# A change to a kernel

A Trainium2 kernel in raw Bass. Each change is traced through the code before it is run; then its result is given, and at the end why.

## The inputs

From the reference program:

~~~python
kernel_name = 'mk_rec_standalone_d1_rec_r8_a6f00c'
_drawn_inputs = setup_inputs
def setup_inputs(seed: int=0):
    np.random.seed(seed)
    _w = jnp.asarray
    def _rec_inputs():
        import jax
        import jax.numpy as jnp
        _rk = jax.random.key(seed)
        r_sequence_ids = jax.random.randint(jax.random.fold_in(_rk, 1), (1024, 200), 35, 109962, jnp.int32)
        return r_sequence_ids
    r_sequence_ids = _rec_inputs()
    def _L0_rec_setup():
        import jax, jax.numpy as jnp
        import numpy as np
        N_ITEMS = 12500
        HIDDEN = 512
        BATCH = 64
        SEQ = 200
        key = jax.random.key(seed)
        k1, k2, k3 = jax.random.split(key, 3)
        sequence_ids = jax.random.randint(k1, (BATCH, SEQ), 0, 13750, dtype=jnp.int64 if jax.config.jax_enable_x64 else jnp.int32)
        emb_table = jax.random.normal(k2, (N_ITEMS, HIDDEN), dtype=jnp.float32) * 0.02
        proj_w = jax.random.normal(k3, (HIDDEN, N_ITEMS), dtype=jnp.float32) * 0.02
        proj_b = jnp.zeros((N_ITEMS,), dtype=jnp.float32)
        return {'sequence_ids': sequence_ids, 'emb_table': emb_table, 'proj_w': proj_w, 'proj_b': proj_b}
    _L0_rec_all = _L0_rec_setup()
    _L0_rec_in = {k: v for k, v in _L0_rec_all.items() if k in ('emb_table', 'proj_w', 'proj_b')}
    del _L0_rec_all
    return {'r_sequence_ids': r_sequence_ids, 'L0_rec_emb_table': _L0_rec_in['emb_table'], 'L0_rec_proj_w': _L0_rec_in['proj_w'], 'L0_rec_proj_b': _L0_rec_in['proj_b']}
def setup_inputs(seed=0):
    import zlib
    import numpy as np
    out = dict(_drawn_inputs(seed))
    spreads = {'L0_rec_proj_b': (0.0, 0.1)}
    factors = {'L0_rec_emb_table': 2.918, 'L0_rec_proj_w': 2.914}
    for name, (base, spread) in spreads.items():
        noise = np.random.default_rng([zlib.crc32(name.encode()), seed]).standard_normal(out[name].shape)
        drawn = base * np.exp(spread * noise) if base else spread * noise
        out[name] = jnp.asarray(drawn.astype(out[name].dtype))
    for name, factor in factors.items():
        out[name] = (out[name] * factor).astype(out[name].dtype)
    return out
~~~

## The kernel

This version passes the check below. Parts that the changes do not touch are left out, as marked.

~~~python
import concourse.bass as bass
from concourse import mybir
from contextlib import ExitStack
def mean_embedding_projection(nc, ids, table, proj, bias, out, FAST=26,
                              JOIN=(0, 10, 14, 17, 20, 22, 24, 26)):
    F32, F32R, BF16 = mybir.dt.float32, mybir.dt.float32r, mybir.dt.bfloat16
    I32, U32 = mybir.dt.int32, mybir.dt.uint32
    ALU, ACT, AX = mybir.AluOpType, mybir.ActivationFunctionType, mybir.AxisListType
    P = 128
    USERS, SEQ = ids.shape
    ITEMS, HID = table.shape
    TILES = USERS // P
    K = HID // P
    TOP = 8
    BW = 500
    NB = ITEMS // BW
    BACK = 1
    TURNS = TOP // BACK
    ROUNDS = 5
    SORTED = ROUNDS * TOP
    REST = SORTED - FAST
    REST_AT = 14
    LISTED = -(-FAST // TOP) * TOP
    RAW, SPLIT, BIAS, ROWS, PLACED, BANKS = 2, 5, 4, 12, 2, 6
    CH = 2
    ON_PE, DIAGS = ((0, FAST), (18, FAST), (24, FAST)), 4
    RAW_MORE, MORE_LOADS = 2, 16
    ACT_TILES, BOTH_TILES = 1, 5
    PART_AT = (0, 32, 64)
    BIAS_ROWS = PART_AT[-1] + NB
    COLS = FAST * TILES
    GROUP, STAGE = 1, 11
    AGAIN = LISTED - FAST
    MORE = -(-(SEQ - FAST) // TOP)
    KEY_OPS = 4
    SORT_OPS = KEY_OPS + 2 * ROUNDS
    SORT_NEXT, SELECT_NEXT = (1, 5, 9, 13, 17), 19
    TURN_AHEAD, MEAN_AHEAD, REST_AHEAD, SUM_AHEAD = 1, 3, 3, 3
    RAW_AT = TILES * (SEQ + -(-(SEQ - FAST) // TOP))
    VALUES, PLACE, TOTALS, BEFORE = P, P + REST, 2 * P, 2 * P + 2 * TILES
    assert NB * BW == ITEMS and FAST % CH == 0 and ROWS % CH == 0 and STAGE * GROUP * BW >= TILES * SEQ
    assert len(SORT_NEXT) == ROUNDS and PLACE < TOTALS
    assert NB <= PART_AT[1] and BIAS_ROWS <= P
    start = [max(0, q - (SPLIT - 1)) if t else 0 for t, q in enumerate(JOIN)]
    LOADS = start[-1] + NB
    steps = []
    for q in range(LOADS):
        for t in range(1, TILES):
            if JOIN[t] == q:
                steps += [(x, t, 1) for x in range(start[t], q)]
# ... lines 51 to 53 left out
    UNITS = len(units)
# ... lines 55 to 57 left out
    joined = [min(r for r, (_, x) in enumerate(units) if x == t) for t in range(TILES)]
    stores, at = [], 0
    for q, first, n in steps:
# ... lines 61 to 69 left out
    by_pe = [j in pe_columns[t] for t in range(TILES) for j in range(FAST)]
# ... lines 71 to 73 left out
    GATHER_LEAD = 5
    LATE_LOAD, REST_FIRST_AT = 7, 18
    def column_due(c):
        t, j = divmod(c, FAST)
        if by_pe[c]:
            return joined[t] - 2
        begin, end = joined[t - 1] - 2 if t > 1 else 0, joined[t] - SUM_AHEAD
        return begin + (end - begin) * j // (dve_last[t] - FAST * t)
    ONCE = RAW + RAW_MORE
    raw_slot = [q if q <= ONCE else (q - 1) % ONCE if q < MORE_LOADS else q % RAW for q in range(LOADS)]
    raw_turn = [sum(raw_slot[x] == raw_slot[q] for x in range(q + 1)) for q in range(LOADS)]
    raw_last = [max((x for x in range(q) if raw_slot[x] == raw_slot[q]), default=None) for q in range(LOADS)]
    assert MORE_LOADS < JOIN[TILES // 2] and RAW_AT + BW <= (STAGE - K) * BW
    split_due = [None] * SPLIT + [min(last_unit[q - SPLIT] + 1, first_unit[q] - 1) for q in range(SPLIT, LOADS)]
    w_view = proj.rearrange("(k p) n -> p k n", p=P)
    out_view = out.rearrange("(m p) n -> p m n", p=P)
    ids_view = ids.rearrange("(m p) s -> p m s", p=P)
    bias_view = bias.rearrange("(b n) -> b n", n=BW)
    ctx = ExitStack()
    with ctx:
        def sb(name, shape, dt):
            return ctx.enter_context(nc.sbuf_tensor(name, shape, dt))
        def sem(name):
            return ctx.enter_context(nc.semaphore(name))
        ids_sb = sb("ids_sb", [P, TILES, SEQ], I32)
        shift = sb("shift", [P, SEQ], F32)
        key = sb("key", [P, SEQ], F32)
        top = sb("top", [P, TILES, SORTED], F32)
        index = sb("index", [P, TILES, SORTED], U32)
        count = sb("count", [P, TILES], F32)
# ... lines 104 to 115 left out
        before = sb("before", [P, TILES], F32)
# ... lines 117 to 125 left out
        bias_parts = sb("bias_parts", [BIAS_ROWS, BW], BF16)
        pick = sb("pick", [BIAS_ROWS, NB], BF16)
        placed = sb("placed", [P, PLACED, P], F32)
        rank = sb("rank", [P, 1], F32)
        chosen = sb("chosen", [P, REST], F32)
        value = sb("value", [P, 1], F32)
        rest_index = sb("rest_index", [P, TILES], U32)
        rest_rows = sb("rest_rows", [P, HID], F32)
        rest_mean = sb("rest_mean", [P, HID], F32)
        rows = sb("rows", [P, ROWS, HID], F32)
        mean = sb("mean", [P, HID], F32)
        ident = sb("ident", [P, P], F32)
        with ExitStack() as over_means:
            raw_more = []
            for part in ("hi", "lo"):
                over_means.enter_context(nc.sbuf_tensor(f"before_raw_{part}", [P, TILES // 2, K * P], F32))
                raw_more.append(over_means.enter_context(nc.sbuf_tensor(f"raw_at_{part}", [P, K, BW], F32)))
                over_means.enter_context(nc.sbuf_tensor(f"behind_raw_{part}", [P, TILES // 2 * K * P - K * BW], F32))
        mean_hi = sb("mean_hi", [P, TILES, K * P], F32R)
        mean_lo = sb("mean_lo", [P, TILES, K * P], F32R)
        fb_key = sb("fb_key", [P, SEQ + AGAIN], F32)
        fb_top = sb("fb_top", [P, TOP], F32)
        fb_index = sb("fb_index", [P, TOP], U32)
        fb_rows = sb("fb_rows", [P, BACK, HID], F32)
        w_raw = sb("w_raw", [P, RAW, K, BW], F32)
        with ExitStack() as over_halves:
            last_halves = []
            for part in ("hi", "lo"):
                over_halves.enter_context(nc.sbuf_tensor(f"before_diags_{part}", [P, SPLIT - 1, K, BW], F32))
                last_halves.append(over_halves.enter_context(nc.sbuf_tensor(f"diags_at_{part}", [P, K * BW], F32)))
        w_hi = sb("w_hi", [P, SPLIT, K, BW], F32R)
        w_lo = sb("w_lo", [P, SPLIT, K, BW], F32R)
        bias_sb = sb("bias_sb", [P, BIAS, BW], F32)
        stage = sb("stage", [P, STAGE, GROUP, BW], F32)
        slot_row = diag[:, 0].bitcast(I32)
        first_diags = [half[:, P * i:P * (i + 1)] for half in last_halves for i in range(K * BW // P)]
        start_area = stage[:].rearrange("p g m n -> p (g m n)")
        valid = start_area[:, 0:TILES * SEQ].rearrange("p (t s) -> p t s", t=TILES)
        over = start_area[:, TILES * SEQ:TILES * (SEQ + MORE)].rearrange("p (t r) -> p t r", t=TILES)
        raw_once = start_area[:, (STAGE - K) * BW:].rearrange("p (k n) -> p k n", k=K)
        bias_raw = start_area[0:BIAS_ROWS, RAW_AT:RAW_AT + BW]
        acc = ctx.enter_context(nc.psum_tensor("acc", [P, BANKS, 512], F32))
        turned = ctx.enter_context(nc.psum_tensor("turned", [P, K * P], F32))
        sums = ctx.enter_context(nc.psum_tensor("sums", [P, HID], F32))
        overs = sums[0:1]
        first_list = acc[:, BANKS - 1]
        s_ids0 = sem("first_ids_loaded")
        s_ids = sem("ids_loaded")
# ... lines 174 to 194 left out
        s_added = sem("columns_added_by_tensor")
        s_summed = sem("columns_summed")
        s_cleared = sem("sums_cleared")
        s_mean = sem("means_ready")
        s_turned = sem("means_turned")
        s_mean_hi = sem("mean_hi_ready")
        s_mean_lo = sem("mean_lo_ready")
# ... lines 202 to 211 left out
        s_moved_by_act = sem("banks_freed_by_act")
        s_moved_by_dve = sem("banks_freed_by_dve")
        s_masks = sem("masks_ready")
        s_diag = sem("diagonals_ready")
        s_bias_zero = sem("bias_rows_zeroed")
        s_bias_raw = sem("bias_rows_loaded")
        s_bias_hi = sem("bias_high_ready")
        s_bias_parts = sem("bias_split_steps")
        s_pick = sem("pick_steps")
        s_stored = [sem(f"stored{i}") for i in range(STAGE)]
        block = ctx.enter_context(nc.Block())
        def further(engine, t):
            return engine.value_load(need[0:1, t + TILES:t + TILES + 1], min_val=0, max_val=MORE)
        def further_before(engine, t):
            return engine.value_load(need[0:1, t:t + 1], min_val=0, max_val=MORE * TILES)
        def wait_moved(engine, r):
            engine.wait_ge(s_moved_by_act if by_act[r] else s_moved_by_dve, nth_moved[r] + 1)
        def wait_used(engine, c):
            engine.wait_ge(s_added if by_pe[c] else s_summed, nth[c] + 1)
        def raw(q):
            if raw_slot[q] == ONCE:
                return raw_once
            return w_raw[:, raw_slot[q]] if raw_slot[q] < RAW else raw_more[raw_slot[q] - RAW][:]
        def diagonal_of(c):
            return first_diags[c] if c < FAST else diag[:, nth[c] % DIAGS]
        def list_of(t):
            return turned if t else first_list
        @block.sync
        def _(sp):
            def load_w(q):
                if raw_last[q] is not None:
                    sp.wait_ge(s_w_lo, raw_last[q] + 1)
                sp.dma_start(raw(q), w_view[:, :, bass.ts(q % NB, BW)]).then_inc(s_raw[raw_slot[q]], 16)
            def load_bias(i):
                if i >= BIAS:
                    wait_moved(sp, late_last[i - BIAS])
                sp.dma_start(bias_sb[:, i % BIAS], bias_view[late[i] % NB:late[i] % NB + 1].to_broadcast([P, BW])).then_inc(
                    s_bias[i % BIAS], 16)
            def store(g):
                r, q, first, n = stores[g]
                wait_moved(sp, r + n - 1)
                sp.dma_start(out_view[:, first:first + n, bass.ts(q % NB, BW)],
                             stage[:, g % STAGE, 0:n]).then_inc(s_stored[g % STAGE], 16)
            sp.dma_start(ids_sb[:, 0], ids_view[:, 0]).then_inc(s_ids0, 16)
            sp.dma_start(ids_sb[:, 1:], ids_view[:, 1:]).then_inc(s_ids, 16)
            for q in range(RAW):
                load_w(q)
            sp.wait_ge(s_bias_zero, 1)
            for at in PART_AT:
                sp.dma_start(bias_raw[at:at + NB], bias_view).then_inc(s_bias_raw, 16)
            first_loads = [q for q in range(LOADS) if raw_last[q] is None or raw_last[q] < SPLIT]
            for q in first_loads[RAW:]:
                if q == LATE_LOAD:
                    sp.wait_ge(s_rows[(FAST - 1) % ROWS], 16 * ((FAST - 1) // ROWS + 1))
                load_w(q)
                if q == ONCE:
                    for i in range(BIAS):
                        load_bias(i)
            sp.wait_ge(s_bias_parts, 3)
            for r in range(UNITS):
                for g in range(len(stores)):
                    if stores[g][0] + stores[g][3] - 1 == r:
                        store(g)
                for q in range(len(first_loads), LOADS):
                    if split_due[raw_last[q]] == r:
                        load_w(q)
                for i in range(BIAS, len(late)):
                    if r == late_last[i - BIAS]:
                        load_bias(i)
            for i in range(STAGE):
                sp.wait_ge(s_stored[i], 16 * len(range(i, len(stores), STAGE)))
        @block.gpsimd
        def _(pool):
            def alone():
                pool.sem_inc(s_pool_passed, 1)
            pool.memset(ident[:], 0.0).then_inc(s_ident, 1)
            pool.wait_ge(s_ident, 1)
            pool.affine_select(out=ident[:], in_=ident[:], compare_op=ALU.not_equal, fill=1.0, base=0,
                               pattern=[[-1, P]], channel_multiplier=1).then_inc(s_ident, 1)
            pool.iota(limit[:], pattern=[[TOP, MORE]], base=FAST, channel_multiplier=0).then_inc(s_ident, 1)
            pool.iota(slot_row, pattern=[[1, P]], base=0, channel_multiplier=0).then_inc(s_ident, 1)
            pool.iota(slot_col[:], pattern=[[1, 1]], base=0, channel_multiplier=1).then_inc(s_ident, 1)
            pool.memset(ones_b[:], 1.0).then_inc(s_ident, 1)
            pool.wait_ge(s_ident, 6)
            pool.affine_select(out=earlier[:], in_=ones_b[:], compare_op=ALU.is_ge, fill=0.0, base=-1,
                               pattern=[[1, P]], channel_multiplier=-1).then_inc(s_ident, 1)
            def gather(dst, column):
                return pool.indirect_dma_start(
                    out=dst, out_offset=None, in_=table,
                    in_offset=bass.IndirectOffsetOnAxis(ap=column, axis=0),
                    bounds_check=ITEMS - 1, oob_is_err=False)
            for t in range(TILES):
                for j in range(FAST):
                    c = FAST * t + j
                    if j == REST_AT:
                        pool.wait_ge(s_rest_index, t + 1)
                        if t:
                            pool.wait_ge(s_rest, t)
                        else:
                            pool.wait_ge(s_rest_zeroed, 1)
                        alone()
                        gather(rest_rows[:], rest_index[:, t:t + 1]).then_inc(s_rest_rows, 16)
                    if j % TOP == 0:
                        pool.wait_ge(s_index, ROUNDS * t + j // TOP + 1)
                    if c % CH == 0:
                        if c < ROWS:
                            pool.wait_ge(s_zeroed, c // CH + 1)
                        else:
                            wait_used(pool, c - ROWS + CH - 1)
                        if t > 1 and column_due(c) > GATHER_LEAD:
                            wait_moved(pool, column_due(c) - GATHER_LEAD - 1)
                        alone()
                    elif j % TOP == 0:
                        alone()
                    gather(rows[:, c % ROWS], index[:, t, j:j + 1]).then_inc(s_rows[c % ROWS], 16)
                pool.wait_ge(s_need, 1)
                rounds = further(pool, t)
                with pool.If(rounds > 0):
                    rounds_before = further_before(pool, t)
                    with pool.Fori(0, rounds) as r:
                        for turn in range(TURNS):
                            pool.wait_ge(s_fb_go, TURNS * (rounds_before + r) + (turn + 1))
                            alone()
                            for c in range(BACK):
                                gather(fb_rows[:, c], fb_index[:, BACK * turn + c:BACK * turn + c + 1]).then_inc(
                                    s_fb_rows, 16)
        @block.scalar
        def _(act):
            def clear(g):
                nc.scalar.activation(rows[:, CH * g:CH * (g + 1)].rearrange("p c d -> p (c d)"),
                                     zero[:, 0:1].to_broadcast([P, CH * HID]), ACT.Copy).then_inc(s_zeroed, 1)
            def diagonal(c):
                if nth[c] >= len(pe_columns[0]) + DIAGS:
                    act.wait_ge(s_added, nth[c] - DIAGS + 1)
                t, j = divmod(c, FAST)
                nc.scalar.activation(diagonal_of(c), ident[:], ACT.Copy, scale=mask[:, t, j:j + 1]).then_inc(s_diag, 1)
            def move_out(r):
                g = max(x for x in range(len(stores)) if stores[x][0] <= r)
                if r == stores[g][0] and g >= STAGE:
                    act.wait_ge(s_stored[g % STAGE], 16 * (g // STAGE))
                act.wait_ge(s_product, r + 1)
                nc.scalar.activation(stage[:, g % STAGE, r - stores[g][0]], acc[:, r % BANKS, 0:BW],
                                     ACT.Copy).then_inc(s_moved_by_act, 1)
            def w_high(q):
                if q >= SPLIT:
                    act.wait_ge(s_product, last_unit[q - SPLIT] + 1)
                if q == SPLIT - 1:
                    act.wait_ge(s_added, len(pe_columns[0]))
                act.wait_ge(s_raw[raw_slot[q]], 16 * raw_turn[q])
                nc.scalar.activation(w_hi[:, q % SPLIT], raw(q), ACT.Copy).then_inc(s_w_hi, 1)
            def mean_high(t):
                act.wait_ge(s_turned, t + 1)
                if t == TILES // 2:
                    act.wait_ge(s_w_lo, MORE_LOADS)
                nc.scalar.activation(mean_hi[:, t], turned[:], ACT.Copy).then_inc(s_mean_hi, 1)
            def place(t):
                act.wait_ge(s_rest_index, t + 1)
                nc.scalar.activation(placed[:, t % PLACED], list_of(t)[:, 0:P], ACT.Copy).then_inc(s_placed, 1)
            def rest_share(t):
                if t < len(ON_PE):
                    act.wait_ge(s_added, sum(len(x) for x in pe_columns[0:t + 1]))
                act.wait_ge(s_rest, t + 1)
                nc.scalar.activation(rest_mean[:], turned[:], ACT.Copy,
                                     scale=inv_count[:, t:t + 1]).then_inc(s_rest_mean, 1)
            act.wait_ge(s_const, 1)
            for g in range(ROWS // CH):
                clear(g)
            nc.scalar.activation(rest_rows[:], zero[:, 0:1].to_broadcast([P, HID]), ACT.Copy).then_inc(s_rest_zeroed, 1)
            w_high(0)
            act.wait_ge(s_masks, 2)
            for c in pe_columns[0][0:8]:
                diagonal(c)
            w_high(1)
            act.wait_ge(s_bias_raw, 16 * len(PART_AT))
            nc.scalar.activation(bias_parts[:], bias_raw, ACT.Copy).then_inc(s_bias_hi, 1)
            for c in pe_columns[0][8:]:
                diagonal(c)
# ... lines 389 to 393 left out
            for r in range(UNITS):
# ... lines 395 to 398 left out
                for t in range(1, TILES):
                    if r + (2 if t < len(ON_PE) else REST_AHEAD) == joined[t]:
                        rest_share(t)
                for c in range(FAST, COLS):
                    if by_pe[c] and column_due(c) == r + 1:
                        diagonal(c)
                for q in range(SPLIT, LOADS):
                    if split_due[q] == r:
                        w_high(q)
                if by_act[r]:
                    move_out(r)
        @block.vector
        def _(dve):
            def alone():
                dve.sem_inc(s_dve_passed, 1)
            def keys(dst, t, step, at):
                dve.tensor_scalar(shift[:], ids_sb[:, t], 0.0, float(ITEMS), ALU.is_lt, ALU.mult).then_inc(step, 1)
                dve.wait_ge(step, at + 1)
                dve.tensor_tensor(dst, shift[:], ids_sb[:, t], ALU.add).then_inc(step, 1)
                dve.wait_ge(step, at + 2)
                dve.tensor_scalar(dst, dst, 0.0, -1.0, ALU.max, ALU.mult).then_inc(step, 1)
                dve.wait_ge(step, at + 3)
                dve.tensor_scalar(dst, dst, float(ITEMS), 0.0, ALU.add, ALU.max).then_inc(step, 1)
                dve.wait_ge(step, at + 4)
            def sort(t, r):
                at = SORT_OPS * t
                if r == 0:
                    keys(key[:], t, s_sort, at)
                eight = top[:, t, TOP * r:TOP * (r + 1)]
                dve.max(eight, key[:]).then_inc(s_sort, 1)
                dve.wait_ge(s_sort, at + KEY_OPS + 2 * r + 1)
                dve.tensor_scalar(index[:, t, TOP * r:TOP * (r + 1)], eight, -1.0, float(ITEMS),
                                  ALU.mult, ALU.add).then_inc(s_index, 1)
                dve.match_replace(key[:], eight, key[:], -1.0).then_inc(s_sort, 1)
                dve.wait_ge(s_sort, at + KEY_OPS + 2 * r + 2)
            def add_further(t):
                rounds = further(dve, t)
                with dve.If(rounds > 0):
# ... lines 437 to 439 left out
                    for r in range(LISTED // TOP):
                        dve.max(fb_top[:], fb_key[:, 0:SEQ]).then_inc(s_fb[t], 1)
                        dve.wait_ge(s_fb[t], at + 2 * r + 1)
                        dve.match_replace(fb_key[:, 0:SEQ], fb_top[:], fb_key[:, 0:SEQ], -1.0).then_inc(s_fb[t], 1)
                        dve.wait_ge(s_fb[t], at + 2 * r + 2)
                    at += 2 * (LISTED // TOP) + 1
                    dve.tensor_copy(fb_key[:, SEQ:], fb_top[:, TOP - AGAIN:]).then_inc(s_fb[t], 1)
                    dve.wait_ge(s_fb[t], at)
                    per_round = TOP + 2
                    with dve.Fori(0, rounds) as r:
                        step = per_round * r + at
                        dve.max(fb_top[:], fb_key[:]).then_inc(s_fb[t], 1)
                        dve.wait_ge(s_fb[t], step + 1)
                        alone()
                        dve.match_replace(fb_key[:], fb_top[:], fb_key[:], -1.0).then_inc(s_fb[t], 1)
                        dve.tensor_scalar(fb_index[:], fb_top[:], -1.0, float(ITEMS), ALU.mult, ALU.add)
                        for turn in range(TURNS):
# ... lines 457 to 459 left out
                            for c in range(BACK):
                                dve.tensor_tensor(sums[:], sums[:], fb_rows[:, c], ALU.add).then_inc(s_fb[t], 1)
                                dve.wait_ge(s_fb[t], step + (2 + BACK * turn + c + 1))
                            alone()
            def add_column(c):
                t, j = divmod(c, FAST)
                dve.wait_ge(s_rows[c % ROWS], 16 * (c // ROWS + 1))
                if j == 0:
                    dve.wait_ge(s_mean, t)
                    dve.tensor_scalar(sums[:], rows[:, c % ROWS], mask[:, t, j:j + 1], None, ALU.mult).then_inc(s_summed, 1)
                else:
                    dve.wait_ge(s_summed, nth[c])
                    dve.scalar_tensor_tensor(sums[:], rows[:, c % ROWS], mask[:, t, j:j + 1], sums[:], ALU.mult,
                                             ALU.add).then_inc(s_summed, 1)
            def choose(t):
                if t:
                    dve.wait_ge(s_listed, t)
                dve.tensor_scalar(select[:], slots[:], through[:, t:t + 1], None, ALU.is_lt).then_inc(s_select, 1)
                dve.wait_ge(s_select, 2 * t + 1)
                dve.scalar_tensor_tensor(select[:], slots[:], before[:, t:t + 1], select[:], ALU.is_ge,
                                         ALU.mult).then_inc(s_select, 1)
            def fill_slots(t):
                dve.wait_ge(s_listed, t + 1)
                dve.tensor_scalar(rank[:], list_of(t)[:, PLACE:PLACE + 1], -1.0, own_slot[:], ALU.mult, ALU.add).then_inc(s_slot, 1)
                dve.wait_ge(s_slot, 3 * t + 1)
                dve.scalar_tensor_tensor(chosen[:], slots[:, 0:REST], rank[:], list_of(t)[:, VALUES:VALUES + REST],
                                         ALU.is_equal, ALU.mult).then_inc(s_slot, 1)
                dve.wait_ge(s_slot, 3 * t + 2)
                dve.tensor_reduce(value[:], chosen[:], AX.X, ALU.add).then_inc(s_slot, 1)
                dve.wait_ge(s_slot, 3 * t + 3)
                dve.tensor_scalar(rest_index[:, t:t + 1], value[:], -1.0, float(ITEMS),
                                  ALU.mult, ALU.add).then_inc(s_rest_index, 1)
            def sum_further(t):
                if t:
                    dve.wait_ge(s_summed, nth[dve_last[t]] + 1)
                else:
                    dve.memset(sums[:], 0.0).then_inc(s_cleared, 1)
                    dve.wait_ge(s_cleared, 1)
                add_further(t)
            def first_mean():
                dve.tensor_scalar(rest_mean[:], sums[:], inv_count[:, 0:1], None, ALU.mult).then_inc(s_further_mean, 1)
                dve.wait_ge(s_further_mean, 1)
                dve.wait_ge(s_rest, 1)
                dve.wait_ge(s_added, len(pe_columns[0]))
                dve.scalar_tensor_tensor(mean[:], turned[:], inv_count[:, 0:1], rest_mean[:], ALU.mult,
                                         ALU.add).then_inc(s_mean, 1)
            def mean_of(t):
                dve.wait_ge(s_turned, t)
                dve.wait_ge(s_rest_mean, t)
                dve.scalar_tensor_tensor(mean[:], sums[:], inv_count[:, t:t + 1], rest_mean[:], ALU.mult,
                                         ALU.add).then_inc(s_mean, 1)
            def mean_low(t):
                dve.wait_ge(s_mean_hi, t + 1)
                dve.tensor_tensor(mean_lo[:, t], turned[:], mean_hi[:, t].bitcast(F32), ALU.subtract).then_inc(
                    s_mean_lo, 1)
            def w_low(q):
                dve.wait_ge(s_w_hi, q + 1)
                half = K // 2
                dve.tensor_tensor(w_lo[:, q % SPLIT, 0:half], raw(q)[:, 0:half],
                                  w_hi[:, q % SPLIT, 0:half].bitcast(F32), ALU.subtract)
                dve.tensor_tensor(w_lo[:, q % SPLIT, half:], raw(q)[:, half:],
                                  w_hi[:, q % SPLIT, half:].bitcast(F32), ALU.subtract).then_inc(s_w_lo, 1)
            def move_out(r):
                q, _ = units[r]
                g = max(x for x in range(len(stores)) if stores[x][0] <= r)
                i = late.index(q)
                if r == late_first[i]:
                    dve.wait_ge(s_bias[i % BIAS], 16 * (i // BIAS + 1))
                if r == stores[g][0] and g >= STAGE:
                    dve.wait_ge(s_stored[g % STAGE], 16 * (g // STAGE))
                dve.wait_ge(s_product, r + 1)
                dve.tensor_tensor(stage[:, g % STAGE, r - stores[g][0]], acc[:, r % BANKS, 0:BW],
                                  bias_sb[:, i % BIAS], ALU.add).then_inc(s_moved_by_dve, 1)
            dve.memset(zero[:], 0.0).then_inc(s_const, 1)
            dve.memset(ones[:], 1.0).then_inc(s_const, 1)
# ... lines 535 to 538 left out
            dve.wait_ge(s_ids, 16)
            dve.tensor_scalar(valid, ids_sb[:], float(ITEMS), None, ALU.is_lt).then_inc(s_count, 1)
            dve.wait_ge(s_count, 1)
            dve.tensor_reduce(count[:], valid, AX.X, ALU.add).then_inc(s_count, 1)
            dve.wait_ge(s_count, 2)
            dve.tensor_scalar(many[:, 0:TILES], count[:], -float(FAST), 0.0, ALU.add, ALU.max).then_inc(s_count, 1)
            dve.tensor_scalar(many[:, TILES:], count[:], float(SORTED), None, ALU.is_gt).then_inc(s_count, 1)
            dve.tensor_scalar(count1[:], count[:], 1.0, None, ALU.max).then_inc(s_count, 1)
            dve.wait_ge(s_ident, 7)
            dve.tensor_tensor(over, count[:].rearrange("p (t o) -> p t o", o=1).to_broadcast([P, TILES, MORE]),
                              limit[:].rearrange("p (o r) -> p o r", o=1).to_broadcast([P, TILES, MORE]),
                              ALU.is_gt).then_inc(s_count, 1)
            dve.tensor_copy(slots[:], slot_row).then_inc(s_masks, 1)
            dve.wait_ge(s_masks, 1)
            dve.tensor_tensor(mask[:], count[:].rearrange("p (t o) -> p t o", o=1).to_broadcast([P, TILES, FAST]),
                              slots[:, 0:FAST].rearrange("p (o j) -> p o j", o=1).to_broadcast([P, TILES, FAST]),
                              ALU.is_gt).then_inc(s_masks, 1)
            dve.tensor_copy(own_slot[:], slot_col[:])
            dve.wait_ge(s_count, 5)
            dve.reciprocal(inv_count[:], count1[:]).then_inc(s_count, 1)
            dve.wait_ge(s_totals, 1)
            dve.tensor_scalar(misses[:], first_list[:, TOTALS + TILES:TOTALS + 2 * TILES], 0.5, None, ALU.is_lt).then_inc(s_count, 1)
            dve.wait_ge(s_count, 8)
            dve.scalar_tensor_tensor(fits[:], first_list[:, TOTALS:TOTALS + TILES], P + 0.5, misses[:], ALU.is_lt,
                                     ALU.mult).then_inc(s_count, 1)
            dve.wait_ge(s_count, 9)
            dve.tensor_tensor(rest[:], many[:, 0:TILES], fits[:], ALU.mult).then_inc(s_count, 1)
            dve.tensor_scalar(misses[:], fits[:], -1.0, 1.0, ALU.mult, ALU.add).then_inc(s_count, 1)
            dve.wait_ge(s_overs, 1)
            dve.tensor_scalar(hit[:].rearrange("o t r -> o (t r)"), overs[0:1, 0:TILES * MORE], 1.0, None,
# ... lines 569 to 571 left out
            dve.wait_ge(s_count, 13)
            dve.tensor_tensor(through[:], before[:], rest[:], ALU.add).then_inc(s_count, 1)
            dve.wait_ge(s_count, 14)
            choose(0)
# ... lines 576 to 578 left out
            low, lowest = (slice(at, at + NB) for at in PART_AT[1:])
            dve.tensor_tensor(pick[:], ident[0:BIAS_ROWS, 0:NB], ident[0:BIAS_ROWS, low], ALU.add).then_inc(s_pick, 1)
            dve.wait_ge(s_pick, 1)
            dve.tensor_tensor(pick[:], pick[:], ident[0:BIAS_ROWS, lowest], ALU.add).then_inc(s_pick, 1)
            dve.wait_ge(s_count, 15)
            dve.memset(rounds_f[:, 0:1], 0.0)
            for t in range(1, TILES):
                dve.tensor_reduce(rounds_f[:, t:t + 1], hit[:, 0:t].rearrange("o t r -> o (t r)"), AX.X, ALU.add)
            dve.tensor_reduce(rounds_f[:, TILES:], hit[:], AX.X, ALU.add).then_inc(s_count, 1)
            dve.wait_ge(s_count, 16)
            dve.tensor_copy(need[:], rounds_f[:]).then_inc(s_need, 1)
# ... lines 590 to 595 left out
            dve.tensor_tensor(bias_parts[low], bias_raw[low], bias_parts[low], ALU.subtract)
            dve.tensor_tensor(bias_raw[lowest], bias_raw[lowest], bias_parts[lowest], ALU.subtract).then_inc(s_bias_parts, 1)
            dve.wait_ge(s_bias_parts, 1)
            dve.tensor_copy(bias_parts[lowest], bias_raw[lowest]).then_inc(s_bias_parts, 1)
            dve.wait_ge(s_bias_parts, 2)
            dve.tensor_tensor(bias_parts[lowest], bias_raw[lowest], bias_parts[lowest], ALU.subtract).then_inc(
                s_bias_parts, 1)
            choose(1)
            w_low(2)
            sum_further(0)
            w_low(3)
            for r in range(ROUNDS):
                sort(2, r)
            first_mean()
            mean_low(0)
            for c in range(FAST, FAST + 4):
                add_column(c)
            fill_slots(1)
            w_low(4)
            for r in range(UNITS):
                if not by_act[r]:
                    move_out(r)
                if r and r in joined[:-1]:
                    fill_slots(joined.index(r) + 1)
                for q in range(SPLIT, LOADS):
                    if split_due[q] == r:
                        w_low(q)
                for t in range(1, len(ON_PE)):
                    if r + 2 == joined[t]:
                        mean_of(t)
# ... lines 626 to 641 left out
        def _(pe):
            def turn(t):
                pe.wait_ge(s_mean, t + 1)
                if t:
                    pe.wait_ge(s_mean_lo, t)
                for k in range(K):
                    last = nc.tensor.transpose(turned[:, k * P:(k + 1) * P], mean[:, k * P:(k + 1) * P], ident[:])
                last.then_inc(s_turned, 1)
            def list_rest(t):
                pe.wait_ge(s_select, 2 * t + 2)
                if t:
                    pe.wait_ge(s_mean_lo, t)
                place_in = list_of(t)
                nc.tensor.transpose(place_in[:, 0:P], select[:], ident[:])
                nc.tensor.matmul(place_in[:, VALUES:VALUES + REST], select[:], top[:, t, FAST:SORTED], start=True, stop=True)
                nc.tensor.matmul(place_in[:, PLACE:PLACE + 1], select[:], before[:, t:t + 1],
                                 start=True, stop=True).then_inc(s_listed, 1)
            def sum_rest(t):
                pe.wait_ge(s_placed, t + 1)
                pe.wait_ge(s_rest_rows, 16 * (t + 1))
                nc.tensor.matmul(turned[:], placed[:, t % PLACED], rest_rows[:], start=t > 0,
                                 stop=t >= len(ON_PE)).then_inc(s_rest, 1)
            def sum_column(c):
                t, j = divmod(c, FAST)
                pe.wait_ge(s_rows[c % ROWS], 16 * (c // ROWS + 1))
                pe.wait_ge(s_diag, nth[c] + 1)
                nc.tensor.matmul(turned[:], diagonal_of(c), rows[:, c % ROWS], start=j == 0,
                                 stop=j == FAST - 1).then_inc(s_added, 1)
            pe.wait_ge(s_count, 6)
            pe.wait_ge(s_const, 2)
            pe.wait_ge(s_ident, 7)
            nc.tensor.matmul(first_list[:, TOTALS:TOTALS + 2 * TILES], ones_b[:], many[:], start=True, stop=True).then_inc(s_totals, 1)
            nc.tensor.matmul(overs[0:1, 0:TILES * MORE], ones[:], start_area[:, TILES * SEQ:TILES * (SEQ + MORE)],
                             start=True, stop=True).then_inc(s_overs, 1)
            pe.wait_ge(s_count, 10)
            nc.tensor.matmul(first_list[:, BEFORE:BEFORE + TILES], earlier[:], rest[:], start=True, stop=True).then_inc(s_before, 1)
            pe.wait_ge(s_count, 14)
            list_rest(0)
            for c in pe_columns[0]:
# ... lines 681 to 683 left out
            turn(0)
            pe.wait_ge(s_bias_parts, 3)
            pe.wait_ge(s_pick, 2)
            for r in range(UNITS):
                for t in range(1, TILES):
                    if r == (column_due(FAST * t + ON_PE[t][0]) if t < len(ON_PE) else joined[t] - REST_AHEAD):
                        sum_rest(t)
                for c in range(FAST, COLS):
                    if by_pe[c] and column_due(c) == r:
                        sum_column(c)
                if r + TURN_AHEAD in joined[1:]:
                    turn(joined.index(r + TURN_AHEAD))
                q, t = units[r]
                if r == first_unit[q]:
                    pe.wait_ge(s_w_lo, q + 1)
                if r >= BANKS:
                    wait_moved(pe, r - BANKS)
                bank = acc[:, r % BANKS, 0:BW]
                if r == joined[t]:
                    pe.wait_ge(s_mean_hi, t + 1)
                for part in range(3):
                    if r == joined[t] and part == 2:
                        pe.wait_ge(s_mean_lo, t + 1)
                    for k in range(K):
                        hi, lo = (x[:, t, k * P:(k + 1) * P] for x in (mean_hi, mean_lo))
# ... lines 709 to 714 left out
                if by_act[r]:
                    last = nc.tensor.matmul(bank, pick[:, q % NB:q % NB + 1].to_broadcast([BIAS_ROWS, P]), bias_parts[:],
                                            start=False, stop=True)
                last.then_inc(s_product, 1)
_INS = ["r_sequence_ids", "L0_rec_emb_table", "L0_rec_proj_w", "L0_rec_proj_b"]
def kernel(**inputs):
# ... lines 721 to 726 left out
    for name in _INS:
        a = _np.ascontiguousarray(inputs[name])
        arrays[f"in_{name}_dram"] = a
        args.append(nc.dram_tensor(f"in_{name}_dram", a.shape, _mybir.dt.from_np(a.dtype), kind="ExternalInput").ap())
    shape = (arrays["in_r_sequence_ids_dram"].shape[0], arrays["in_L0_rec_proj_w_dram"].shape[1])
    args.append(nc.dram_tensor("out_0_dram", shape, _mybir.dt.float32, kind="ExternalOutput").ap())
# ... lines 733 to 736 left out
~~~

## The check

Each version is built for the chip and then run in the instruction-level simulator with its race detector on. The run must end, and the outputs must be finite and agree with the reference within bounds. A version can fail by a data race, a semaphore race, a deadlock, NaN or inf, wrong values, a read of memory that it has not written, or a refusal by the build. The simulator fills memory that was never written with NaN and refuses most reads of bytes that still belong to an earlier tile.

## Change 1, to the kernel above

~~~diff
--- before.py
+++ after.py
@@ -12,8 +12,12 @@
     TILES = USERS // P
     K = HID // P
     TOP = 8
-    BW = 500
+    BW = 512
     NB = ITEMS // BW
+    TAIL_FROM = NB * BW
+    TAIL = ITEMS - TAIL_FROM
+    PART = TAIL // 2
+    AT_ONCE = 512 // P
     BACK = 1
     TURNS = TOP // BACK
     ROUNDS = 5
@@ -29,7 +33,7 @@
     PART_AT = (0, 32, 64)
     BIAS_ROWS = PART_AT[-1] + NB
     COLS = FAST * TILES
-    GROUP, STAGE = 1, 11
+    GROUP, STAGE = 1, 10
     AGAIN = LISTED - FAST
     MORE = -(-(SEQ - FAST) // TOP)
     KEY_OPS = 4
@@ -38,7 +42,7 @@
     TURN_AHEAD, MEAN_AHEAD, REST_AHEAD, SUM_AHEAD = 1, 3, 3, 3
     RAW_AT = TILES * (SEQ + -(-(SEQ - FAST) // TOP))
     VALUES, PLACE, TOTALS, BEFORE = P, P + REST, 2 * P, 2 * P + 2 * TILES
-    assert NB * BW == ITEMS and FAST % CH == 0 and ROWS % CH == 0 and STAGE * GROUP * BW >= TILES * SEQ
+    assert PART * 2 == TAIL and PART <= P and TILES == 2 * AT_ONCE and FAST % CH == 0 and ROWS % CH == 0 and STAGE * GROUP * BW >= TILES * SEQ
     assert len(SORT_NEXT) == ROUNDS and PLACE < TOTALS
     assert NB <= PART_AT[1] and BIAS_ROWS <= P
     start = [max(0, q - (SPLIT - 1)) if t else 0 for t, q in enumerate(JOIN)]
@@ -85,10 +89,16 @@
     raw_last = [max((x for x in range(q) if raw_slot[x] == raw_slot[q]), default=None) for q in range(LOADS)]
     assert MORE_LOADS < JOIN[TILES // 2] and RAW_AT + BW <= (STAGE - K) * BW
     split_due = [None] * SPLIT + [min(last_unit[q - SPLIT] + 1, first_unit[q] - 1) for q in range(SPLIT, LOADS)]
+    tail_uses = (("products", 0), ("products", 1), ("turns", 0), ("turns", 1),
+                 ("products", 2), ("products", 3), ("turns", 2), ("turns", 3))
+    tail_due = [joined[-1] + at for at in (12, 14, 16, 17, 18, 20, 22, 23)]
+    TAIL_LOAD_DUE, TAIL_SPLIT_DUE = joined[-1] + 4, joined[-1] + 9
+    assert tail_due[-1] < UNITS
     w_view = proj.rearrange("(k p) n -> p k n", p=P)
     out_view = out.rearrange("(m p) n -> p m n", p=P)
     ids_view = ids.rearrange("(m p) s -> p m s", p=P)
-    bias_view = bias.rearrange("(b n) -> b n", n=BW)
+    bias_view = bias[0:TAIL_FROM].rearrange("(b n) -> b n", n=BW)
+    tail_bias_view = bias[TAIL_FROM:ITEMS].rearrange("(h p o) -> h p o", h=2, o=1)
     ctx = ExitStack()
     with ctx:
         def sb(name, shape, dt):
@@ -132,6 +142,15 @@
         rest_index = sb("rest_index", [P, TILES], U32)
         rest_rows = sb("rest_rows", [P, HID], F32)
         rest_mean = sb("rest_mean", [P, HID], F32)
+        tail_bias = sb("tail_bias", [P, 2], F32)
+        with ExitStack() as over_rows:
+            def over(name, shape, dt):
+                return over_rows.enter_context(nc.sbuf_tensor(name, shape, dt))
+            tail_raw = over("tail_raw", [P, K, TAIL], F32)
+            tail_hi = over("tail_hi", [P, K, TAIL], F32R)
+            tail_lo = over("tail_lo", [P, K, TAIL], F32R)
+            tail_items = over("tail_items", [P, 2, USERS], F32)
+            tail_stage = over("tail_stage", [P, AT_ONCE, TAIL], F32)
         rows = sb("rows", [P, ROWS, HID], F32)
         mean = sb("mean", [P, HID], F32)
         ident = sb("ident", [P, P], F32)
@@ -140,7 +159,6 @@
             for part in ("hi", "lo"):
                 over_means.enter_context(nc.sbuf_tensor(f"before_raw_{part}", [P, TILES // 2, K * P], F32))
                 raw_more.append(over_means.enter_context(nc.sbuf_tensor(f"raw_at_{part}", [P, K, BW], F32)))
-                over_means.enter_context(nc.sbuf_tensor(f"behind_raw_{part}", [P, TILES // 2 * K * P - K * BW], F32))
         mean_hi = sb("mean_hi", [P, TILES, K * P], F32R)
         mean_lo = sb("mean_lo", [P, TILES, K * P], F32R)
         fb_key = sb("fb_key", [P, SEQ + AGAIN], F32)
@@ -161,7 +179,7 @@
         first_diags = [half[:, P * i:P * (i + 1)] for half in last_halves for i in range(K * BW // P)]
         start_area = stage[:].rearrange("p g m n -> p (g m n)")
         valid = start_area[:, 0:TILES * SEQ].rearrange("p (t s) -> p t s", t=TILES)
-        over = start_area[:, TILES * SEQ:TILES * (SEQ + MORE)].rearrange("p (t r) -> p t r", t=TILES)
+        overrun = start_area[:, TILES * SEQ:TILES * (SEQ + MORE)].rearrange("p (t r) -> p t r", t=TILES)
         raw_once = start_area[:, (STAGE - K) * BW:].rearrange("p (k n) -> p k n", k=K)
         bias_raw = start_area[0:BIAS_ROWS, RAW_AT:RAW_AT + BW]
         acc = ctx.enter_context(nc.psum_tensor("acc", [P, BANKS, 512], F32))
@@ -218,6 +236,12 @@
         s_bias_hi = sem("bias_high_ready")
         s_bias_parts = sem("bias_split_steps")
         s_pick = sem("pick_steps")
+        s_tail_raw = sem("tail_loaded")
+        s_tail_hi = sem("tail_hi_ready")
+        s_tail_lo = sem("tail_lo_ready")
+        s_tail_done = sem("tail_bank_filled")
+        s_tail_freed = sem("tail_bank_freed")
+        s_tail_stored = [sem(f"tail_stored{i}") for i in range(2)]
         s_stored = [sem(f"stored{i}") for i in range(STAGE)]
         block = ctx.enter_context(nc.Block())
         def further(engine, t):
@@ -236,6 +260,8 @@
             return first_diags[c] if c < FAST else diag[:, nth[c] % DIAGS]
         def list_of(t):
             return turned if t else first_list
+        def tail_bank(u):
+            return sums if u % 2 else turned
         @block.sync
         def _(sp):
             def load_w(q):
@@ -252,6 +278,17 @@
                 wait_moved(sp, r + n - 1)
                 sp.dma_start(out_view[:, first:first + n, bass.ts(q % NB, BW)],
                              stage[:, g % STAGE, 0:n]).then_inc(s_stored[g % STAGE], 16)
+            def load_tail():
+                sp.wait_ge(s_summed, COLS - sum(by_pe))
+                sp.wait_ge(s_added, sum(by_pe))
+                sp.dma_start(tail_raw[:], w_view[:, :, TAIL_FROM:ITEMS]).then_inc(s_tail_raw, 16)
+                for h in range(2):
+                    sp.dma_start(tail_bias[0:PART, h:h + 1], tail_bias_view[h]).then_inc(s_tail_raw, 16)
+            def store_tail(u):
+                pair = tail_uses[u][1]
+                sp.wait_ge(s_tail_freed, u + 1)
+                sp.dma_start(out_view[:, 2 * pair:2 * pair + 2, TAIL_FROM:ITEMS],
+                             tail_stage[:, 2 * pair % AT_ONCE:2 * pair % AT_ONCE + 2]).then_inc(s_tail_stored[pair % 2], 16)
             sp.dma_start(ids_sb[:, 0], ids_view[:, 0]).then_inc(s_ids0, 16)
             sp.dma_start(ids_sb[:, 1:], ids_view[:, 1:]).then_inc(s_ids, 16)
             for q in range(RAW):
@@ -275,11 +312,18 @@
                 for q in range(len(first_loads), LOADS):
                     if split_due[raw_last[q]] == r:
                         load_w(q)
+                if r == TAIL_LOAD_DUE:
+                    load_tail()
+                for u in range(len(tail_uses)):
+                    if r == tail_due[u] and tail_uses[u][0] == "turns":
+                        store_tail(u)
                 for i in range(BIAS, len(late)):
                     if r == late_last[i - BIAS]:
                         load_bias(i)
             for i in range(STAGE):
                 sp.wait_ge(s_stored[i], 16 * len(range(i, len(stores), STAGE)))
+            for i in range(2):
+                sp.wait_ge(s_tail_stored[i], 16 * 2)
         @block.gpsimd
         def _(pool):
             def alone():
@@ -405,6 +449,9 @@
                 for q in range(SPLIT, LOADS):
                     if split_due[q] == r:
                         w_high(q)
+                if r == TAIL_SPLIT_DUE:
+                    act.wait_ge(s_tail_raw, 16 * 3)
+                    nc.scalar.activation(tail_hi[:], tail_raw[:], ACT.Copy).then_inc(s_tail_hi, 1)
                 if by_act[r]:
                     move_out(r)
         @block.vector
@@ -545,7 +592,7 @@
             dve.tensor_scalar(many[:, TILES:], count[:], float(SORTED), None, ALU.is_gt).then_inc(s_count, 1)
             dve.tensor_scalar(count1[:], count[:], 1.0, None, ALU.max).then_inc(s_count, 1)
             dve.wait_ge(s_ident, 7)
-            dve.tensor_tensor(over, count[:].rearrange("p (t o) -> p t o", o=1).to_broadcast([P, TILES, MORE]),
+            dve.tensor_tensor(overrun, count[:].rearrange("p (t o) -> p t o", o=1).to_broadcast([P, TILES, MORE]),
                               limit[:].rearrange("p (o r) -> p o r", o=1).to_broadcast([P, TILES, MORE]),
                               ALU.is_gt).then_inc(s_count, 1)
             dve.tensor_copy(slots[:], slot_row).then_inc(s_masks, 1)
@@ -612,7 +659,28 @@
                 add_column(c)
             fill_slots(1)
             w_low(4)
+            def tail_low():
+                dve.wait_ge(s_tail_hi, 1)
+                dve.tensor_tensor(tail_lo[:], tail_raw[:], tail_hi[:].bitcast(F32), ALU.subtract).then_inc(s_tail_lo, 1)
+            def free_tail(u):
+                kind, n = tail_uses[u]
+                dve.wait_ge(s_tail_done, u + 1)
+                if kind == "products":
+                    g, h = divmod(n, 2)
+                    dve.tensor_scalar(tail_items[0:PART, h, 512 * g:512 * (g + 1)], tail_bank(u)[0:PART],
+                                      tail_bias[0:PART, h:h + 1], None, ALU.add).then_inc(s_tail_freed, 1)
+                else:
+                    if n >= 2:
+                        dve.wait_ge(s_tail_stored[n % 2], 16)
+                    at = 2 * n % AT_ONCE
+                    dve.tensor_copy(tail_stage[:, at:at + 2].rearrange("p t n -> p (t n)"),
+                                    tail_bank(u)[:, 0:2 * TAIL]).then_inc(s_tail_freed, 1)
             for r in range(UNITS):
+                for u in range(len(tail_uses)):
+                    if tail_due[u] == r:
+                        free_tail(u)
+                if r == TAIL_SPLIT_DUE:
+                    tail_low()
                 if not by_act[r]:
                     move_out(r)
                 if r and r in joined[:-1]:
@@ -667,6 +735,32 @@
                 pe.wait_ge(s_diag, nth[c] + 1)
                 nc.tensor.matmul(turned[:], diagonal_of(c), rows[:, c % ROWS], start=j == 0,
                                  stop=j == FAST - 1).then_inc(s_added, 1)
+            def fill_tail(u):
+                kind, n = tail_uses[u]
+                if u == 0:
+                    pe.wait_ge(s_tail_lo, 1)
+                    pe.wait_ge(s_mean, TILES)
+                    pe.wait_ge(s_mean_hi, TILES)
+                    pe.wait_ge(s_mean_lo, TILES)
+                if u >= 2:
+                    pe.wait_ge(s_tail_freed, u - 1 if kind == "products" else max(u - 1, 4 * (n // 2) + 2))
+                if kind == "products":
+                    g, h = divmod(n, 2)
+                    bank = tail_bank(u)[0:PART].rearrange("p (t u) -> p t u", t=AT_ONCE)
+                    for part in range(3):
+                        for k in range(K):
+                            high, low = (x[:, k, PART * h:PART * (h + 1)] for x in (tail_hi, tail_lo))
+                            hi, lo = (x[:, AT_ONCE * g:AT_ONCE * (g + 1), k * P:(k + 1) * P] for x in (mean_hi, mean_lo))
+                            first, second = ((high, hi), (low, hi), (high, lo))[part]
+                            last = nc.tensor.matmul(bank, first, second, start=part + k == 0, stop=part == 2 and k == K - 1)
+                else:
+                    for m in range(2):
+                        for h in range(2):
+                            at = TAIL * m + PART * h
+                            t = 2 * n + m
+                            last = nc.tensor.transpose(tail_bank(u)[:, at:at + PART], tail_items[0:PART, h, P * t:P * (t + 1)],
+                                                       ident[0:PART, 0:PART])
+                last.then_inc(s_tail_done, 1)
             pe.wait_ge(s_count, 6)
             pe.wait_ge(s_const, 2)
             pe.wait_ge(s_ident, 7)
@@ -693,6 +787,9 @@
                         sum_column(c)
                 if r + TURN_AHEAD in joined[1:]:
                     turn(joined.index(r + TURN_AHEAD))
+                for u in range(len(tail_uses)):
+                    if tail_due[u] == r:
+                        fill_tail(u)
                 q, t = units[r]
                 if r == first_unit[q]:
                     pe.wait_ge(s_w_lo, q + 1)
~~~

### Trace

1. Hunks in order.
- Constants: `BW = 512`, so `NB` = 24, `TAIL_FROM` = 12288, `TAIL` = 212, `PART` = 106, `AT_ONCE` = 4, `BIAS_ROWS` = 88.
- `STAGE` goes from 11 to 10; the assert is rewritten.
- `tail_uses`, `tail_due`, the due units, and the bias views.
- `tail_bias`, plus five tensors laid under `rows`.
- The `behind_raw` filler is removed; `over` becomes `overrun`.
- Seven new semaphores; `tail_bank` alternates `turned` and `sums`.
- sync: `load_tail`, `store_tail`, final waits.
- scalar: `tail_hi`. vector: `tail_low`, `free_tail`. tensor: `fill_tail`.

2. Do the overlays still land? `raw_more` has `before_raw` 4·512 floats, then `raw_at` 4·512 floats, exactly `mean_hi`'s 4096, so the dropped filler would have been of size 0. `mean_high` for tile 4 keeps `act.wait_ge(s_w_lo, MORE_LOADS)`. The diagonals: 2048/128 = 16 per half, 32 for 26 columns; `before_diags` is four whole slots. `w_high(4)` waits for all of tile 0's `s_added`. Sound.

3. The start area: `stage` has 5120 floats. `valid` is 0..1600, `overrun` 1600..1776, `bias_raw` 1776..2288, `raw_once` 3072..5120. The assert 2288 <= 3072 holds. Stage slot 6 is now the first over `raw_once`; could unit 6 overwrite it too early? Units 0 to 9 are tile 0 only, so unit 6 has q = 6 and its product needs `pe.wait_ge(s_w_lo, q + 1)` = 7, later than `w_low(4)`. `bias_raw` covers slots 3 and 4, and the unit loop begins after `s_bias_parts` 3. No early overwrite.

4. Schedule: starts are 0, 6, 10, 13, 16, 18, 20, 22, so `LOADS` = 46 and 8·24 = 192 units are expected (lines 51 to 57 are left out). Units before q = 26: 24+20+16+13+10+8+6 = 97, hence `joined[7]` = 97. Load is due at 101, split at 106, uses at 109, 111, 113, 114, 115, 117, 119, 120, all below 192. Each tile visits 24 consecutive q, each `q % NB` once. Tile 7's catch-up reads 22..25; slot 22 % 5 is not refilled until q = 27, after its `last_unit`. Consistent.

5. Do the tail tensors fit under `rows`? 3392 ×3 + 8192 + 3392 = 21760 bytes against 12·512·4 = 24576. They fit, without reaching `mean`. Visible growth elsewhere is 384 + 960 + 960 + 192 − 1520 plus some 30 bytes, about 1 KiB. The printed allocations add up to about 206.7 thousand bytes of about 212,800, with lines 104 to 115 and 117 to 125 left out. The total cannot be formed; it is tight, and stays a residual risk.

6. Who still owns `rows` when `tail_raw` arrives? `load_tail` waits `s_summed` >= `COLS - sum(by_pe)` and `s_added` >= `sum(by_pe)`. Every column increments exactly one of them on completion, and each consumer first waited its gather's `s_rows`. The further rows use `fb_rows`, the rest uses `rest_rows`. ACT's `tail_hi`, DVE's `tail_lo` and the later writers follow through `s_tail_raw` and `s_tail_hi`. Ordered.

7. `s_tail_raw` takes three DMAs; the only wait is 48, the full total, so no partial count is trusted. The bias view is (2, 106, 1), giving [106, 1] to `tail_bias[0:PART, h:h+1]`; its DVE reader comes after `s_tail_hi`, hence after 48.

8. Are the PSUM banks free at unit 109? `turned` was last written by `turn(7)` at 96, with readers `mean_high(7)` and `mean_low(7)`; `sums` is last read by the eighth mean. `fill_tail(0)` waits `s_mean`, `s_mean_hi` and `s_mean_lo` at 8, which also completes every mean operand. `rest_share(7)` reads `turned` earlier, as its result feeds that mean. u = 1 follows in PE order. Both banks are released.

9. Later bank waits. u=2: max(1, 2) = 2, both halves in `tail_items`, and `turned` free. u=3: 2, `sums` free. u=4: 3; u=5: 4. u=6: max(5, 6) = 6; u=7: 6. In each case the bank's previous use, u−2, has been freed, and turns 2 and 3 see both halves of g = 1. A release comes from the DVE reader's completion, so PE and DVE never meet in one bank.

10. Products: stationary [128,106], moving [128,4,128], output [106,4,128], one 2 KiB bank. `start` only at part 0, k 0, over 12 matmuls. The Trainium skill's PSUM page has `first_mm` clear the whole bank over the written quadrants, with later matmuls adding; one group only is open in the bank. The sum is hi·hi + lo·hi + hi·lo, with weights stationary, so rows are items and a per-partition bias is right. F32R operands are written as F32R.

11. Turns: input [106,128], identity [106,106], output [128,106] at columns 0, 106, 212, 318, ending at 424. These fp32 transposes accumulate nothing, so repeated clearing of bits is harmless. `tensor_copy` takes exactly 424 columns, all written. t = 2n+m agrees with `out_view[:, 2 * pair:2 * pair + 2, ...]`.

12. `tail_stage`: n=0 at 0, n=1 at 2, n=2 at 0 after `s_tail_stored[0]` 16, n=3 at 2 after [1]. The second DMA on each semaphore is issued after that wait, so 16 can only mean the first. The final waits of 32 match two stores each.

13. Could the engines block? Unit 106: DVE's `tail_low` waits ACT at 106, which waits the load issued by sync at 101. ACT's own `w_high` there may need a product up to 106; PE needs moves up to 100 and splits due by 105, already issued on DVE. Unit 109: DVE waits `fill_tail(0)`, and PE needs units up to 108, moves up to 102, splits due by 107. Sync at 113 waits `s_tail_freed` 3, which DVE meets at the start of its turn 113. At 119, DVE needs the store issued at sync's 113. Sync's wait at 101 needs columns due by about 94. No cycle appears.

14. Bias of the main part: `pick` uses columns 0..24, 32..56 and 64..88, agreeing with 24-row blocks. The unit bank 0:512 is exactly one bank. `over` is now a helper; the printed tensor use was renamed to `overrun`.

15. No fault follows from the printed lines. The riskiest new access is the tail load into bytes of `rows`, closed by `sp.wait_ge(s_summed, COLS - sum(by_pe))` with the `s_added` wait; next is reuse of `turned` and `sums`, closed by `pe.wait_ge(s_mean_lo, TILES)` and `s_tail_freed`. The remaining doubt is a build refusal over the unseen space total. The forecast is a pass.

Verdict before the run: it passes the check (chance of passing: 83 in 100).

### Result

The version passed the check. It also gave the right result on a Trainium2 chip.

## Why change 1 passed

A near version failed with a semaphore race:

~~~text
SemaphoreRace: DVE (I-5306) waits for semaphore $179 tail_stored >= 16, which can be met by SP (I-399) (incremented it to 16) and also by SP (I-403) (incremented it to 32): on hardware the wait may pass after either.
~~~

From that version to this one:

~~~diff
--- before.py
+++ after.py
@@ -242,5 +242,5 @@
         s_tail_done = sem("tail_bank_filled")
         s_tail_freed = sem("tail_bank_freed")
-        s_tail_stored = sem("tail_stored")
+        s_tail_stored = [sem(f"tail_stored{i}") for i in range(2)]
         s_stored = [sem(f"stored{i}") for i in range(STAGE)]
         block = ctx.enter_context(nc.Block())
@@ -289,5 +289,5 @@
                 sp.wait_ge(s_tail_freed, u + 1)
                 sp.dma_start(out_view[:, 2 * pair:2 * pair + 2, TAIL_FROM:ITEMS],
-                             tail_stage[:, 2 * pair % AT_ONCE:2 * pair % AT_ONCE + 2]).then_inc(s_tail_stored, 16)
+                             tail_stage[:, 2 * pair % AT_ONCE:2 * pair % AT_ONCE + 2]).then_inc(s_tail_stored[pair % 2], 16)
             sp.dma_start(ids_sb[:, 0], ids_view[:, 0]).then_inc(s_ids0, 16)
             sp.dma_start(ids_sb[:, 1:], ids_view[:, 1:]).then_inc(s_ids, 16)
@@ -323,5 +323,6 @@
             for i in range(STAGE):
                 sp.wait_ge(s_stored[i], 16 * len(range(i, len(stores), STAGE)))
-            sp.wait_ge(s_tail_stored, 16 * 4)
+            for i in range(2):
+                sp.wait_ge(s_tail_stored[i], 16 * 2)
         @block.gpsimd
         def _(pool):
@@ -671,5 +672,5 @@
                 else:
                     if n >= 2:
-                        dve.wait_ge(s_tail_stored, 16 * (n - 1))
+                        dve.wait_ge(s_tail_stored[n % 2], 16)
                     at = 2 * n % AT_ONCE
                     dve.tensor_copy(tail_stage[:, at:at + 2].rearrange("p t n -> p (t n)"),
@@ -743,5 +744,5 @@
                     pe.wait_ge(s_mean_lo, TILES)
                 if u >= 2:
-                    pe.wait_ge(s_tail_freed, u - 1 if kind == "products" else max(u - 1, 2 * (n // 2) + n // 2 * 2 + 2))
+                    pe.wait_ge(s_tail_freed, u - 1 if kind == "products" else max(u - 1, 4 * (n // 2) + 2))
                 if kind == "products":
                     g, h = divmod(n, 2)
~~~

The place where the change could most easily have broken is the reuse of `tail_stage`. Pairs 0 and 1 fill tiles 0–1 and 2–3 of it; pairs 2 and 3 write the same bytes again, so DVE must know that one particular earlier store has finished reading.

The near version counted all four stores on one semaphore and waited `dve.wait_ge(s_tail_stored, 16 * (n - 1))`. For n = 2 that is 16. Both stores could be in flight, and the message says that 16 "can be met by SP (I-399)" and "also by SP (I-403)". The pairing of those ids with pairs 0 and 1 follows from the values 16 and 32.

The rule is in the message and in the Trainium skill's DMA page: completion is not FIFO per issuing engine, and two DMAs in flight that share a semaphore can fill each other's count. So 16 did not prove that pair 0's store was done.

Here `.then_inc(s_tail_stored[pair % 2], 16)` gives each half its own semaphore, and `dve.wait_ge(s_tail_stored[n % 2], 16)` waits for the half's first store. The second store on that semaphore needs `s_tail_freed`, raised only after this wait. The last hunk is an equal expression: 2 and 6 for n // 2 = 0 and 1 either way.

The trace in hindsight. Step 12 decided it: it names the `tail_stage` reuse and why 16 on each semaphore "can only mean the first". Step 15 ranks other places as riskiest, though they close too.

Step 5 puts the printed allocations at "about 206.7 thousand bytes". They add up to 206736 of about 212,800 bytes, which leaves about 6,100 for the lines left out. Its judgement that the space is tight stands.

Steps 3, 4, 8 and 13 lean on unit numbers that come from `units`, whose lines are left out, and step 5 on a space total it could not form. The pass settles the space doubt and that the program ends in the simulator; the chip run gave the right result.

To carry over. When a change reuses a staging buffer behind DMA stores, check that every store which raises the waited semaphore but is not counted by the wait is ordered after the wait, or after the completion of the stores that the wait counts. A semaphore for each in-flight slot is one way to reach this.
